# A change to a kernel

A Trainium2 kernel in raw Bass. Each change is traced through the code before it is run; then its result is given, and at the end why.

## The kernel

This version passes the check below.

~~~python
import concourse.bass as bass
from concourse import mybir
from contextlib import ExitStack
N_TABLES = 26
def dlrm_tower_kernel(nc, ids, dense, tables, w1, b1, w2, b2, w3, out):
    f32, i32 = mybir.dt.float32, mybir.dt.int32
    ACT, ALU = mybir.ActivationFunctionType, mybir.AluOpType
    P = 128
    T = ids.shape[1]
    F = len(tables) + 1
    G = F - 1
    Q = 4
    SLOT = 32
    SB = P // Q
    HB = SB // 2
    NK = -(-G // Q)
    NG = -(-F // Q)
    H1, H2 = w1.shape[2], w2.shape[1]
    C1, C2 = H1 // P, H2 // P
    def group(q):
        return range(Q * q, min(Q * q + Q, F))
    with ExitStack() as ctx:
        def sb(name, shape, dt=f32):
            return ctx.enter_context(nc.sbuf_tensor(name, shape, dt))
        def ps(name, shape):
            return ctx.enter_context(nc.psum_tensor(name, shape, f32))
        def sem(name):
            return ctx.enter_context(nc.semaphore(name))
        ids_sb = sb("ids_sb", [P, T, N_TABLES], i32)
        ident = sb("ident", [P, P])
        rows = sb("rows", [P, T, F, P])
        feats = [sb(f"feats{i}", [P, SB, Q, SLOT]) for i in range(2)]
        denseT = [sb(f"denseT{i}", [P, P]) for i in range(2)]
        pairs = [sb(f"pairs{i}", [P, NK, P]) for i in range(2)]
        w1_sb = sb("w1_sb", [P, NK + 1, H1])
        w2_sb = sb("w2_sb", [P, C1, H2])
        w3_sb = sb("w3_sb", [P, C2])
        b1_sb = sb("b1_sb", [P, C1])
        b2_sb = sb("b2_sb", [P, C2])
        h1 = [sb(f"h1_{i}", [P, C1, P]) for i in range(2)]
        h2 = [sb(f"h2_{i}", [P, C2, P]) for i in range(2)]
        y = sb("y", [1, T * P])
        tr_ps = [ps(f"tr_ps{i}", [P, Q, P]) for i in range(2)]
        gram_ps = ps("gram_ps", [P, HB, P])
        mlp_ps = [ps(f"mlp_ps{i}", [P, Q, P]) for i in range(2)]
        ids_loaded = sem("ids_loaded")
        small_loaded = sem("small_loaded")
        w1_loaded = sem("w1_loaded")
        w2_loaded = sem("w2_loaded")
        dense_loaded = sem("dense_loaded")
        gathered = [[sem(f"gathered{t}_{q}") for q in range(NG)] for t in range(T)]
        zeroed = sem("zeroed")
        ident_ready = sem("ident_ready")
        pads_ready = sem("pads_ready")
        transposed = sem("transposed")
        feats_by_act = sem("feats_by_act")
        feats_by_dve = sem("feats_by_dve")
        dense_copied = sem("dense_copied")
        gram_done = sem("gram_done")
        pairs_by_act = sem("pairs_by_act")
        pairs_by_dve = sem("pairs_by_dve")
        layer1_done = sem("layer1_done")
        h1_by_act = sem("h1_by_act")
        h1_by_dve = sem("h1_by_dve")
        layer2_done = sem("layer2_done")
        h2_by_act = sem("h2_by_act")
        h2_by_dve = sem("h2_by_dve")
        layer3_done = sem("layer3_done")
        y_ready = sem("y_ready")
        stored = sem("stored")
        def act_groups(n):
            return (n + 1) // 2
        def dve_groups(n):
            return n // 2
        block = ctx.enter_context(nc.Block())
        @block.sync
        def _(sp):
            sp.dma_start(ids_sb[:], ids).then_inc(ids_loaded, 16)
            sp.dma_start(rows[:, :, 0, :], dense.rearrange("(t p) d -> p t d", p=P)).then_inc(dense_loaded, 16)
            sp.dma_start(w1_sb[:], w1).then_inc(w1_loaded, 16)
            sp.dma_start(w2_sb[:], w2.rearrange("(c p) n -> p c n", p=P)).then_inc(w2_loaded, 16)
            sp.dma_start(b1_sb[:], b1).then_inc(small_loaded, 16)
            sp.dma_start(b2_sb[:], b2).then_inc(small_loaded, 16)
            sp.dma_start(w3_sb[:], w3).then_inc(small_loaded, 16)
            sp.wait_ge(y_ready, T)
            sp.dma_start(out, y[:]).then_inc(stored, 16)
            sp.wait_ge(stored, 16)
        @block.gpsimd
        def _(pool):
            nc.gpsimd.memset(ident[:], 0.0).then_inc(zeroed, 1)
            pool.wait_ge(zeroed, 1)
            nc.gpsimd.affine_select(out=ident[:], in_=ident[:], compare_op=ALU.not_equal, fill=1.0, base=0,
                                    pattern=[[-1, P]], channel_multiplier=1).then_inc(ident_ready, 1)
            pool.wait_ge(ids_loaded, 16)
            for t in range(T):
                for f in range(1, F):
                    nc.gpsimd.indirect_dma_start(
                        out=rows[:, t, f, :], out_offset=None, in_=tables[f - 1],
                        in_offset=bass.IndirectOffsetOnAxis(ap=ids_sb[:, t, f - 1:f], axis=0),
                    ).then_inc(gathered[t][f // Q], 16)
        @block.tensor
        def _(pe):
            def transpose_group(t, q):
                n = NG * t + q
                if q == 0:
                    pe.wait_ge(dense_loaded, 16)
                pe.wait_ge(gathered[t][q], 16 * len([f for f in group(q) if f]))
                if n >= 2:
                    if (n - 2) % NG == 0:
                        pe.wait_ge(dense_copied, (n - 2) // NG + 1)
                    if n % 2 == 0:
                        pe.wait_ge(feats_by_act, act_groups(n - 1))
                    else:
                        pe.wait_ge(feats_by_dve, dve_groups(n - 1))
                for c, f in enumerate(group(q)):
                    last = nc.tensor.transpose(tr_ps[n % 2][:, c, :], rows[:, t, f, :], ident[:])
                last.then_inc(transposed, 1)
            def gram(t, h):
                u = 2 * t + h
                if u == 0:
                    pe.wait_ge(pads_ready, 1)
                if h == 0:
                    pe.wait_ge(feats_by_act, act_groups(NG * (t + 1)))
                    pe.wait_ge(feats_by_dve, dve_groups(NG * (t + 1)))
                if u >= 1:
                    pe.wait_ge(pairs_by_act, u)
                    pe.wait_ge(pairs_by_dve, u)
                for i in range(HB):
                    x = feats[t % 2][:, HB * h + i, :, :]
                    last = nc.tensor.matmul(gram_ps[:, i, 0:Q * G], x.rearrange("p s f -> p (s f)"),
                                            x[:, :, 1:F], start=True, stop=True)
                last.then_inc(gram_done, 1)
            def layer1(t):
                if t == 0:
                    pe.wait_ge(w1_loaded, 16)
                else:
                    pe.wait_ge(y_ready, t)
                    pe.wait_ge(h2_by_dve, t)
                pe.wait_ge(pairs_by_act, 2 * (t + 1))
                pe.wait_ge(pairs_by_dve, 2 * (t + 1))
                pe.wait_ge(dense_copied, t + 1)
                for c in range(C1):
                    nc.tensor.matmul(mlp_ps[c // 2][:, c % 2, :], w1_sb[:, NK, P * c:P * (c + 1)], denseT[t % 2][:],
                                     start=True, stop=False)
                    for k in range(NK):
                        last = nc.tensor.matmul(mlp_ps[c // 2][:, c % 2, :], w1_sb[:, k, P * c:P * (c + 1)],
                                                pairs[t % 2][:, k, :], start=False, stop=(k == NK - 1))
                    if c % 2 == 1:
                        last.then_inc(layer1_done, 1)
            def layer2(t):
                if t == 0:
                    pe.wait_ge(w2_loaded, 16)
                for e in range(C2):
                    for c in range(C1):
                        if e == 0 and c == 0:
                            pe.wait_ge(h1_by_act, t + 1)
                        if e == 0 and c == C1 // 2:
                            pe.wait_ge(h1_by_dve, t + 1)
                        last = nc.tensor.matmul(mlp_ps[e][:, 2, :], w2_sb[:, c, P * e:P * (e + 1)], h1[t % 2][:, c, :],
                                                start=(c == 0), stop=(c == C1 - 1))
                    last.then_inc(layer2_done, 1)
            def layer3(t):
                if t == 0:
                    pe.wait_ge(small_loaded, 48)
                for e in range(C2):
                    if e == 0:
                        pe.wait_ge(h2_by_act, t + 1)
                    else:
                        pe.wait_ge(h2_by_dve, t + 1)
                    last = nc.tensor.matmul(mlp_ps[0][0:1, 3, :], w3_sb[:, e:e + 1], h2[t % 2][:, e, :],
                                            start=(e == 0), stop=(e == C2 - 1))
                last.then_inc(layer3_done, 1)
            pe.wait_ge(ident_ready, 1)
            for q in range(NG):
                transpose_group(0, q)
            for t in range(1, T):
                gram(t - 1, 0)
                transpose_group(t, 0)
                gram(t - 1, 1)
                transpose_group(t, 1)
                layer1(t - 1)
                transpose_group(t, 2)
                layer2(t - 1)
                transpose_group(t, 3)
                layer3(t - 1)
                for q in range(4, NG):
                    transpose_group(t, q)
            gram(T - 1, 0)
            gram(T - 1, 1)
            layer1(T - 1)
            layer2(T - 1)
            layer3(T - 1)
        def feats_views(t, q):
            n = NG * t + q
            w = len(group(q))
            src = tr_ps[n % 2][:, 0:w, :].rearrange("p f (s i) -> p s i f", s=Q)
            dst = feats[t % 2][:, :, :, Q * q:Q * q + w].rearrange("p i s f -> p s i f")
            return src, dst
        def pairs_views(t, h, s, j):
            nk = len(range(j, G, Q))
            src = gram_ps[SLOT * s:SLOT * (s + 1), :, G * s + j:G * (s + 1):Q].rearrange("p i k -> p k i")
            dst = pairs[t % 2][SLOT * j:SLOT * (j + 1), 0:nk, SB * s + HB * h:SB * s + HB * (h + 1)]
            return src, dst
        @block.scalar
        def _(act):
            def copy_group(t, q):
                n = NG * t + q
                if n % 2 == 1:
                    return
                act.wait_ge(transposed, n + 1)
                if q == 0:
                    if t >= 2:
                        act.wait_ge(layer1_done, 2 * (t - 1))
                    nc.scalar.activation(denseT[t % 2][:], tr_ps[n % 2][:, 0, :], ACT.Copy).then_inc(dense_copied, 1)
                if t >= 2:
                    act.wait_ge(gram_done, 2 * (t - 1))
                src, dst = feats_views(t, q)
                nc.scalar.activation(dst, src, ACT.Copy).then_inc(feats_by_act, 1)
            def copy_pairs(t, h):
                act.wait_ge(gram_done, 2 * t + h + 1)
                if t >= 2:
                    act.wait_ge(layer1_done, 2 * (t - 1))
                for s in (2, 3):
                    for j in range(Q):
                        src, dst = pairs_views(t, h, s, j)
                        last = nc.scalar.activation(dst, src, ACT.Copy)
                last.then_inc(pairs_by_act, 1)
            def relu1(t):
                if t == 0:
                    act.wait_ge(small_loaded, 48)
                if t >= 2:
                    act.wait_ge(layer2_done, C2 * (t - 1))
                act.wait_ge(layer1_done, 2 * t + 1)
                for c in (0, 1):
                    last = nc.scalar.activation(h1[t % 2][:, c, :], mlp_ps[0][:, c, :], ACT.Relu,
                                                bias=b1_sb[:, c:c + 1])
                last.then_inc(h1_by_act, 1)
            def relu2(t):
                act.wait_ge(layer2_done, C2 * t + 1)
                if t >= 2:
                    act.wait_ge(layer3_done, t - 1)
                nc.scalar.activation(h2[t % 2][:, 0, :], mlp_ps[0][:, 2, :], ACT.Relu,
                                     bias=b2_sb[:, 0:1]).then_inc(h2_by_act, 1)
            def copy_y(t):
                act.wait_ge(layer3_done, t + 1)
                nc.scalar.activation(y[:, P * t:P * (t + 1)], mlp_ps[0][0:1, 3, :], ACT.Copy).then_inc(y_ready, 1)
            for q in range(NG):
                copy_group(0, q)
            for t in range(1, T):
                copy_pairs(t - 1, 0)
                copy_group(t, 0)
                copy_pairs(t - 1, 1)
                copy_group(t, 1)
                relu1(t - 1)
                copy_group(t, 2)
                relu2(t - 1)
                copy_group(t, 3)
                copy_y(t - 1)
                for q in range(4, NG):
                    copy_group(t, q)
            copy_pairs(T - 1, 0)
            copy_pairs(T - 1, 1)
            relu1(T - 1)
            relu2(T - 1)
            copy_y(T - 1)
        @block.vector
        def _(dve):
            def copy_group(t, q):
                n = NG * t + q
                if n % 2 == 0:
                    return
                dve.wait_ge(transposed, n + 1)
                if q == 0:
                    if t >= 2:
                        dve.wait_ge(layer1_done, 2 * (t - 1))
                    nc.vector.tensor_copy(denseT[t % 2][:], tr_ps[n % 2][:, 0, :]).then_inc(dense_copied, 1)
                if t >= 2:
                    dve.wait_ge(gram_done, 2 * (t - 1))
                src, dst = feats_views(t, q)
                nc.vector.tensor_copy(dst, src).then_inc(feats_by_dve, 1)
            def copy_pairs(t, h):
                dve.wait_ge(gram_done, 2 * t + h + 1)
                if t >= 2:
                    dve.wait_ge(layer1_done, 2 * (t - 1))
                for s in (0, 1):
                    for j in range(Q):
                        src, dst = pairs_views(t, h, s, j)
                        last = nc.vector.tensor_copy(dst, src)
                last.then_inc(pairs_by_dve, 1)
            def relu1(t):
                if t == 0:
                    dve.wait_ge(small_loaded, 48)
                if t >= 2:
                    dve.wait_ge(layer2_done, C2 * (t - 1))
                dve.wait_ge(layer1_done, 2 * t + 2)
                for c in (2, 3):
                    last = nc.vector.tensor_scalar(h1[t % 2][:, c, :], mlp_ps[1][:, c - 2, :], b1_sb[:, c:c + 1],
                                                   0.0, ALU.add, ALU.max)
                last.then_inc(h1_by_dve, 1)
            def relu2(t):
                dve.wait_ge(layer2_done, C2 * t + 2)
                if t >= 2:
                    dve.wait_ge(layer3_done, t - 1)
                nc.vector.tensor_scalar(h2[t % 2][:, 1, :], mlp_ps[1][:, 2, :], b2_sb[:, 1:2], 0.0,
                                        ALU.add, ALU.max).then_inc(h2_by_dve, 1)
            for i in range(2):
                nc.vector.memset(feats[i][:, :, :, F:SLOT], 0.0)
                last = nc.vector.memset(pairs[i][SLOT * 2:P, NK - 1, :], 0.0)
            last.then_inc(pads_ready, 1)
            for q in range(NG):
                copy_group(0, q)
            for t in range(1, T):
                copy_pairs(t - 1, 0)
                copy_group(t, 0)
                copy_pairs(t - 1, 1)
                copy_group(t, 1)
                relu1(t - 1)
                copy_group(t, 2)
                relu2(t - 1)
                for q in range(3, NG):
                    copy_group(t, q)
            copy_pairs(T - 1, 0)
            copy_pairs(T - 1, 1)
            relu1(T - 1)
            relu2(T - 1)
def kernel(**inputs):
    import numpy as np
    import concourse.bacc as bacc
    from concourse import mybir
    from concourse.bass_utils import run_bass_kernel_spmd as run
    P, F, Q = 128, N_TABLES + 1, 4
    nc = bacc.Bacc("TRN2", target_bir_lowering=False, num_devices=1)
    arrays = {}
    def give(name, a):
        a = np.ascontiguousarray(a)
        arrays[f"in_{name}"] = a
        return nc.dram_tensor(f"in_{name}", a.shape, mybir.dt.from_np(a.dtype), kind="ExternalInput").ap()
    ids = np.asarray(inputs["ids"])
    B = ids.shape[0]
    ids = give("ids", ids.reshape(B // P, P, N_TABLES).transpose(1, 0, 2))
    dense = give("dense", np.asarray(inputs["r_dense_features"]))
    tables = [give(f"tbl_{n}", np.asarray(inputs[f"tbl_{n}"])) for n in range(N_TABLES)]
    W1 = np.asarray(inputs["W_top1"])
    NK = -(-(F - 1) // Q)
    w1 = np.zeros((P, NK + 1, W1.shape[1]), W1.dtype)
    at = 0
    for f in range(F):
        for g in range(f + 1, F):
            w1[32 * ((g - 1) % Q) + f, (g - 1) // Q] = W1[at]
            at += 1
    w1[:, NK] = W1[at:]
    w1 = give("w1", w1)
    b1 = give("b1", np.asarray(inputs["b_top1"]).reshape(-1, P).T)
    w2 = give("w2", np.asarray(inputs["W_top2"]))
    b2 = give("b2", np.asarray(inputs["b_top2"]).reshape(-1, P).T)
    w3 = give("w3", np.asarray(inputs["W_top3"]).reshape(-1, P).T)
    out = nc.dram_tensor("out_0", (B, 1), mybir.dt.float32, kind="ExternalOutput").ap()
    dlrm_tower_kernel(nc, ids, dense, tables, w1, b1, w2, b2, w3, out.rearrange("b o -> o b"))
    r = run(nc, [arrays], core_ids=[0])
    return r.results[0]["out_0"]
~~~

## The check

Each version is built for the chip and then run in the instruction-level simulator with its race detector on. The run must end, and the outputs must be finite and agree with the reference within bounds. A version can fail by a data race, a semaphore race, a deadlock, NaN or inf, wrong values, a read of memory that it has not written, or a refusal by the build. The simulator fills memory that was never written with NaN and refuses most reads of bytes that still belong to an earlier tile.

## Change 1, to the kernel above

~~~diff
--- before.py
+++ after.py
@@ -2,23 +2,30 @@
 from concourse import mybir
 from contextlib import ExitStack
 N_TABLES = 26
-def dlrm_tower_kernel(nc, ids, dense, tables, w1, b1, w2, b2, w3, out):
-    f32, i32 = mybir.dt.float32, mybir.dt.int32
+CHUNKS = 8
+SELECTED = 7
+def dlrm_tower_kernel(nc, ids, ids_rows, dense, sel_tables, tables, w1, b1, w2, b2, w3, out):
+    f32, f32r, i32 = mybir.dt.float32, mybir.dt.float32r, mybir.dt.int32
     ACT, ALU = mybir.ActivationFunctionType, mybir.AluOpType
     P = 128
     T = ids.shape[1]
-    F = len(tables) + 1
+    S = len(sel_tables)
+    F = S + 1 + len(tables)
+    M = F - S
+    RP = sel_tables[0].shape[0] // CHUNKS
     G = F - 1
     Q = 4
     SLOT = 32
     SB = P // Q
     HB = SB // 2
     NK = -(-G // Q)
-    NG = -(-F // Q)
+    NG = -(-M // Q)
     H1, H2 = w1.shape[2], w2.shape[1]
     C1, C2 = H1 // P, H2 // P
+    TB = 3
+    OB = 4
     def group(q):
-        return range(Q * q, min(Q * q + Q, F))
+        return range(Q * q, min(Q * q + Q, M))
     with ExitStack() as ctx:
         def sb(name, shape, dt=f32):
             return ctx.enter_context(nc.sbuf_tensor(name, shape, dt))
@@ -26,10 +33,17 @@
             return ctx.enter_context(nc.psum_tensor(name, shape, f32))
         def sem(name):
             return ctx.enter_context(nc.semaphore(name))
-        ids_sb = sb("ids_sb", [P, T, N_TABLES], i32)
+        ids_sb = sb("ids_sb", [P, T, M - 1], i32)
         ident = sb("ident", [P, P])
-        rows = sb("rows", [P, T, F, P])
-        feats = [sb(f"feats{i}", [P, SB, Q, SLOT]) for i in range(2)]
+        rows = sb("rows", [P, T, M, P])
+        feats = sb("feats", [P, T, SB, Q, SLOT])
+        ids_bc = [sb(f"ids_bc{i}", [RP, T * P], i32) for i in range(TB)]
+        tab = [sb(f"tab{i}", [RP, CHUNKS, P]) for i in range(TB)]
+        tab_hi = [sb(f"tab_hi{i}", [RP, CHUNKS, P], f32r) for i in range(2)]
+        tab_lo = [sb(f"tab_lo{i}", [RP, CHUNKS, P], f32r) for i in range(2)]
+        onehot = [sb(f"onehot{i}", [RP, T * P], f32r) for i in range(OB)]
+        row_of_i = sb("row_of_i", [RP, CHUNKS], i32)
+        row_of = sb("row_of", [RP, CHUNKS])
         denseT = [sb(f"denseT{i}", [P, P]) for i in range(2)]
         pairs = [sb(f"pairs{i}", [P, NK, P]) for i in range(2)]
         w1_sb = sb("w1_sb", [P, NK + 1, H1])
@@ -49,6 +63,14 @@
         w2_loaded = sem("w2_loaded")
         dense_loaded = sem("dense_loaded")
         gathered = [[sem(f"gathered{t}_{q}") for q in range(NG)] for t in range(T)]
+        ids_bc_loaded = [sem(f"ids_bc_loaded{i}") for i in range(TB)]
+        tab_loaded = [sem(f"tab_loaded{i}") for i in range(TB)]
+        row_numbers = sem("row_numbers")
+        hi_ready = sem("hi_ready")
+        lo_ready = sem("lo_ready")
+        onehot_ready = sem("onehot_ready")
+        onehot_used = sem("onehot_used")
+        selected_copied = sem("selected_copied")
         zeroed = sem("zeroed")
         ident_ready = sem("ident_ready")
         pads_ready = sem("pads_ready")
@@ -68,15 +90,27 @@
         layer3_done = sem("layer3_done")
         y_ready = sem("y_ready")
         stored = sem("stored")
+        def by_act(n):
+            return n < NG or n % 2 == 0
         def act_groups(n):
-            return (n + 1) // 2
+            return len([m for m in range(n) if by_act(m)])
         def dve_groups(n):
-            return n // 2
+            return n - act_groups(n)
         block = ctx.enter_context(nc.Block())
         @block.sync
         def _(sp):
             sp.dma_start(ids_sb[:], ids).then_inc(ids_loaded, 16)
-            sp.dma_start(rows[:, :, 0, :], dense.rearrange("(t p) d -> p t d", p=P)).then_inc(dense_loaded, 16)
+            for i in range(S):
+                if i >= TB:
+                    sp.wait_ge(onehot_ready, CHUNKS * (i - TB + 1))
+                    sp.wait_ge(lo_ready, i - TB + 1)
+                sp.dma_start(ids_bc[i % TB][:], ids_rows[i, :].partition_broadcast(RP)).then_inc(
+                    ids_bc_loaded[i % TB], 16)
+                sp.dma_start(tab[i % TB][:], sel_tables[i].rearrange("(p c) d -> p c d", c=CHUNKS)).then_inc(
+                    tab_loaded[i % TB], 16)
+                if i == 0:
+                    sp.dma_start(rows[:, :, 0, :], dense.rearrange("(t p) d -> p t d", p=P)).then_inc(
+                        dense_loaded, 16)
             sp.dma_start(w1_sb[:], w1).then_inc(w1_loaded, 16)
             sp.dma_start(w2_sb[:], w2.rearrange("(c p) n -> p c n", p=P)).then_inc(w2_loaded, 16)
             sp.dma_start(b1_sb[:], b1).then_inc(small_loaded, 16)
@@ -91,20 +125,34 @@
             pool.wait_ge(zeroed, 1)
             nc.gpsimd.affine_select(out=ident[:], in_=ident[:], compare_op=ALU.not_equal, fill=1.0, base=0,
                                     pattern=[[-1, P]], channel_multiplier=1).then_inc(ident_ready, 1)
+            nc.gpsimd.iota(row_of_i[:], pattern=[[1, CHUNKS]], base=0, channel_multiplier=CHUNKS).then_inc(
+                row_numbers, 1)
             pool.wait_ge(ids_loaded, 16)
             for t in range(T):
-                for f in range(1, F):
+                for m in range(1, M):
                     nc.gpsimd.indirect_dma_start(
-                        out=rows[:, t, f, :], out_offset=None, in_=tables[f - 1],
-                        in_offset=bass.IndirectOffsetOnAxis(ap=ids_sb[:, t, f - 1:f], axis=0),
-                    ).then_inc(gathered[t][f // Q], 16)
+                        out=rows[:, t, m, :], out_offset=None, in_=tables[m - 1],
+                        in_offset=bass.IndirectOffsetOnAxis(ap=ids_sb[:, t, m - 1:m], axis=0),
+                    ).then_inc(gathered[t][m // Q], 16)
         @block.tensor
         def _(pe):
+            def select(i):
+                pe.wait_ge(hi_ready, i + 1)
+                pe.wait_ge(lo_ready, i + 1)
+                if i >= 2:
+                    pe.wait_ge(selected_copied, i - 1)
+                bank = gram_ps[:, Q * (i % 2):Q * (i % 2 + 1), :].rearrange("p a b -> p (a b)")
+                for c in range(CHUNKS):
+                    o = CHUNKS * i + c
+                    pe.wait_ge(onehot_ready, o + 1)
+                    nc.tensor.matmul(bank, tab_hi[i % 2][:, c, :], onehot[o % OB][:], start=(c == 0), stop=False)
+                    nc.tensor.matmul(bank, tab_lo[i % 2][:, c, :], onehot[o % OB][:], start=False,
+                                     stop=(c == CHUNKS - 1)).then_inc(onehot_used, 1)
             def transpose_group(t, q):
                 n = NG * t + q
                 if q == 0:
                     pe.wait_ge(dense_loaded, 16)
-                pe.wait_ge(gathered[t][q], 16 * len([f for f in group(q) if f]))
+                pe.wait_ge(gathered[t][q], 16 * len([m for m in group(q) if m]))
                 if n >= 2:
                     if (n - 2) % NG == 0:
                         pe.wait_ge(dense_copied, (n - 2) // NG + 1)
@@ -112,13 +160,14 @@
                         pe.wait_ge(feats_by_act, act_groups(n - 1))
                     else:
                         pe.wait_ge(feats_by_dve, dve_groups(n - 1))
-                for c, f in enumerate(group(q)):
-                    last = nc.tensor.transpose(tr_ps[n % 2][:, c, :], rows[:, t, f, :], ident[:])
+                for c, m in enumerate(group(q)):
+                    last = nc.tensor.transpose(tr_ps[n % 2][:, c, :], rows[:, t, m, :], ident[:])
                 last.then_inc(transposed, 1)
             def gram(t, h):
                 u = 2 * t + h
                 if u == 0:
                     pe.wait_ge(pads_ready, 1)
+                    pe.wait_ge(selected_copied, S)
                 if h == 0:
                     pe.wait_ge(feats_by_act, act_groups(NG * (t + 1)))
                     pe.wait_ge(feats_by_dve, dve_groups(NG * (t + 1)))
@@ -126,7 +175,7 @@
                     pe.wait_ge(pairs_by_act, u)
                     pe.wait_ge(pairs_by_dve, u)
                 for i in range(HB):
-                    x = feats[t % 2][:, HB * h + i, :, :]
+                    x = feats[:, t, HB * h + i, :, :]
                     last = nc.tensor.matmul(gram_ps[:, i, 0:Q * G], x.rearrange("p s f -> p (s f)"),
                                             x[:, :, 1:F], start=True, stop=True)
                 last.then_inc(gram_done, 1)
@@ -171,22 +220,26 @@
                                             start=(e == 0), stop=(e == C2 - 1))
                 last.then_inc(layer3_done, 1)
             pe.wait_ge(ident_ready, 1)
-            for q in range(NG):
+            for i in range(S):
+                select(i)
+                if i >= 1 and i - 1 < NG:
+                    transpose_group(0, i - 1)
+            for q in range(max(S - 1, 0), NG):
                 transpose_group(0, q)
-            for t in range(1, T):
-                gram(t - 1, 0)
-                transpose_group(t, 0)
-                gram(t - 1, 1)
-                transpose_group(t, 1)
-                layer1(t - 1)
-                transpose_group(t, 2)
-                layer2(t - 1)
-                transpose_group(t, 3)
-                layer3(t - 1)
-                for q in range(4, NG):
-                    transpose_group(t, q)
-            gram(T - 1, 0)
-            gram(T - 1, 1)
+            for t in range(T):
+                gram(t, 0)
+                if t == 0:
+                    transpose_group(1, 0)
+                    transpose_group(1, 1)
+                else:
+                    layer1(t - 1)
+                gram(t, 1)
+                if t > 0:
+                    layer2(t - 1)
+                    layer3(t - 1)
+                if t + 1 < T:
+                    for q in range(2 if t == 0 else 0, NG):
+                        transpose_group(t + 1, q)
             layer1(T - 1)
             layer2(T - 1)
             layer3(T - 1)
@@ -194,7 +247,7 @@
             n = NG * t + q
             w = len(group(q))
             src = tr_ps[n % 2][:, 0:w, :].rearrange("p f (s i) -> p s i f", s=Q)
-            dst = feats[t % 2][:, :, :, Q * q:Q * q + w].rearrange("p i s f -> p s i f")
+            dst = feats[:, t, :, :, S + Q * q:S + Q * q + w].rearrange("p i s f -> p s i f")
             return src, dst
         def pairs_views(t, h, s, j):
             nk = len(range(j, G, Q))
@@ -203,6 +256,16 @@
             return src, dst
         @block.scalar
         def _(act):
+            def make_hi(i):
+                act.wait_ge(tab_loaded[i % TB], 16 * (i // TB + 1))
+                if i >= 2:
+                    act.wait_ge(onehot_used, CHUNKS * (i - 1))
+                nc.scalar.activation(tab_hi[i % 2][:], tab[i % TB][:], ACT.Copy).then_inc(hi_ready, 1)
+            def copy_selected(i):
+                act.wait_ge(onehot_used, CHUNKS * (i + 1))
+                src = gram_ps[:, Q * (i % 2):Q * (i % 2 + 1), :].rearrange("p t (s i) -> p t s i", s=Q)
+                dst = feats[:, :, :, :, i].rearrange("p t i s -> p t s i")
+                nc.scalar.activation(dst, src, ACT.Copy).then_inc(selected_copied, 1)
             def copy_group(t, q):
                 n = NG * t + q
                 if n % 2 == 1:
@@ -244,27 +307,48 @@
             def copy_y(t):
                 act.wait_ge(layer3_done, t + 1)
                 nc.scalar.activation(y[:, P * t:P * (t + 1)], mlp_ps[0][0:1, 3, :], ACT.Copy).then_inc(y_ready, 1)
-            for q in range(NG):
+            for i in range(S):
+                make_hi(i)
+                if i >= 1:
+                    copy_selected(i - 1)
+                if i >= 2 and i - 2 < NG:
+                    copy_group(0, i - 2)
+            copy_selected(S - 1)
+            for q in range(max(S - 2, 0), NG):
                 copy_group(0, q)
-            for t in range(1, T):
-                copy_pairs(t - 1, 0)
-                copy_group(t, 0)
-                copy_pairs(t - 1, 1)
-                copy_group(t, 1)
-                relu1(t - 1)
-                copy_group(t, 2)
-                relu2(t - 1)
-                copy_group(t, 3)
-                copy_y(t - 1)
-                for q in range(4, NG):
-                    copy_group(t, q)
-            copy_pairs(T - 1, 0)
-            copy_pairs(T - 1, 1)
+            for t in range(T):
+                copy_pairs(t, 0)
+                if t == 0:
+                    copy_group(1, 0)
+                    copy_group(1, 1)
+                else:
+                    relu1(t - 1)
+                copy_pairs(t, 1)
+                if t > 0:
+                    relu2(t - 1)
+                    copy_y(t - 1)
+                if t + 1 < T:
+                    for q in range(2 if t == 0 else 0, NG):
+                        copy_group(t + 1, q)
             relu1(T - 1)
             relu2(T - 1)
             copy_y(T - 1)
         @block.vector
         def _(dve):
+            def make_lo(i):
+                dve.wait_ge(hi_ready, i + 1)
+                if i >= 2:
+                    dve.wait_ge(onehot_used, CHUNKS * (i - 1))
+                nc.vector.tensor_tensor(tab_lo[i % 2][:], tab[i % TB][:], tab_hi[i % 2][:].bitcast(f32),
+                                        ALU.subtract).then_inc(lo_ready, 1)
+            def make_onehots(i):
+                dve.wait_ge(ids_bc_loaded[i % TB], 16 * (i // TB + 1))
+                for c in range(CHUNKS):
+                    o = CHUNKS * i + c
+                    if o >= OB:
+                        dve.wait_ge(onehot_used, o - OB + 1)
+                    nc.vector.tensor_scalar(onehot[o % OB][:], ids_bc[i % TB][:], row_of[:, c:c + 1], None,
+                                            ALU.is_equal).then_inc(onehot_ready, 1)
             def copy_group(t, q):
                 n = NG * t + q
                 if n % 2 == 0:
@@ -303,24 +387,29 @@
                     dve.wait_ge(layer3_done, t - 1)
                 nc.vector.tensor_scalar(h2[t % 2][:, 1, :], mlp_ps[1][:, 2, :], b2_sb[:, 1:2], 0.0,
                                         ALU.add, ALU.max).then_inc(h2_by_dve, 1)
+            nc.vector.memset(feats[:].rearrange("p t i s f -> p (t i s) f")[:, :, F:SLOT], 0.0)
             for i in range(2):
-                nc.vector.memset(feats[i][:, :, :, F:SLOT], 0.0)
                 last = nc.vector.memset(pairs[i][SLOT * 2:P, NK - 1, :], 0.0)
             last.then_inc(pads_ready, 1)
-            for q in range(NG):
-                copy_group(0, q)
-            for t in range(1, T):
-                copy_pairs(t - 1, 0)
-                copy_group(t, 0)
-                copy_pairs(t - 1, 1)
-                copy_group(t, 1)
-                relu1(t - 1)
-                copy_group(t, 2)
-                relu2(t - 1)
-                for q in range(3, NG):
-                    copy_group(t, q)
-            copy_pairs(T - 1, 0)
-            copy_pairs(T - 1, 1)
+            dve.wait_ge(row_numbers, 1)
+            nc.vector.tensor_copy(row_of[:], row_of_i[:]).then_inc(row_numbers, 1)
+            dve.wait_ge(row_numbers, 2)
+            for i in range(S):
+                make_lo(i)
+                make_onehots(i)
+            for t in range(T):
+                copy_pairs(t, 0)
+                if t == 0:
+                    copy_group(1, 0)
+                    copy_group(1, 1)
+                else:
+                    relu1(t - 1)
+                copy_pairs(t, 1)
+                if t > 0:
+                    relu2(t - 1)
+                if t + 1 < T:
+                    for q in range(2 if t == 0 else 0, NG):
+                        copy_group(t + 1, q)
             relu1(T - 1)
             relu2(T - 1)
 def kernel(**inputs):
@@ -337,24 +426,30 @@
         return nc.dram_tensor(f"in_{name}", a.shape, mybir.dt.from_np(a.dtype), kind="ExternalInput").ap()
     ids = np.asarray(inputs["ids"])
     B = ids.shape[0]
-    ids = give("ids", ids.reshape(B // P, P, N_TABLES).transpose(1, 0, 2))
+    rows_of = [np.asarray(inputs[f"tbl_{n}"]).shape[0] for n in range(N_TABLES)]
+    chosen = [n for n in range(N_TABLES) if rows_of[n] == min(rows_of)][:SELECTED]
+    others = [n for n in range(N_TABLES) if n not in chosen]
+    order = [n + 1 for n in chosen] + [0] + [n + 1 for n in others]
+    ids_rows = give("ids_rows", ids[:, chosen].T)
+    ids = give("ids", ids[:, others].reshape(B // P, P, len(others)).transpose(1, 0, 2))
     dense = give("dense", np.asarray(inputs["r_dense_features"]))
-    tables = [give(f"tbl_{n}", np.asarray(inputs[f"tbl_{n}"])) for n in range(N_TABLES)]
+    sel_tables = [give(f"tbl_{n}", np.asarray(inputs[f"tbl_{n}"])) for n in chosen]
+    tables = [give(f"tbl_{n}", np.asarray(inputs[f"tbl_{n}"])) for n in others]
     W1 = np.asarray(inputs["W_top1"])
     NK = -(-(F - 1) // Q)
     w1 = np.zeros((P, NK + 1, W1.shape[1]), W1.dtype)
-    at = 0
+    row = {pair: n for n, pair in enumerate((f, g) for f in range(F) for g in range(f + 1, F))}
     for f in range(F):
         for g in range(f + 1, F):
-            w1[32 * ((g - 1) % Q) + f, (g - 1) // Q] = W1[at]
-            at += 1
-    w1[:, NK] = W1[at:]
+            pair = min(order[f], order[g]), max(order[f], order[g])
+            w1[32 * ((g - 1) % Q) + f, (g - 1) // Q] = W1[row[pair]]
+    w1[:, NK] = W1[len(row):]
     w1 = give("w1", w1)
     b1 = give("b1", np.asarray(inputs["b_top1"]).reshape(-1, P).T)
     w2 = give("w2", np.asarray(inputs["W_top2"]))
     b2 = give("b2", np.asarray(inputs["b_top2"]).reshape(-1, P).T)
     w3 = give("w3", np.asarray(inputs["W_top3"]).reshape(-1, P).T)
     out = nc.dram_tensor("out_0", (B, 1), mybir.dt.float32, kind="ExternalOutput").ap()
-    dlrm_tower_kernel(nc, ids, dense, tables, w1, b1, w2, b2, w3, out.rearrange("b o -> o b"))
+    dlrm_tower_kernel(nc, ids, ids_rows, dense, sel_tables, tables, w1, b1, w2, b2, w3, out.rearrange("b o -> o b"))
     r = run(nc, [arrays], core_ids=[0])
     return r.results[0]["out_0"]
~~~

### Trace

**Step 1. Hunks in order.**
- Header: `S` selected tables, `M = F - S`, `RP`, `NG` from `M`, `TB = 3`, `OB = 4`; `group(q)` runs to `M`.
- SBUF: `ids_sb` and `rows` shrink. `feats` becomes one tensor over all `T`. New: `ids_bc`, `tab`, `tab_hi`, `tab_lo`, `onehot`, `row_of_i`, `row_of`.
- Semaphores: eight new names or lists. `act_groups` and `dve_groups` now count through `by_act(n)`, which is `n < NG or n % 2 == 0`.
- Sync: `S` pairs of loads in a ring of 3; dense load moves after the first pair.
- Pool: `iota` added; gathers run over `M - 1` tables.
- PE: `select(i)` writes `gram_ps` slots 0-3 or 4-7; transposes interleave with it; `gram` reads `feats[:, t]`; main loop reordered.
- `feats_views`: column offset `S`.
- ACT: `make_hi`, `copy_selected`, new prologue and main loop.
- DVE: `make_lo`, `make_onehots`; its prologue `for q in range(NG): copy_group(0, q)` is gone.
- Host: table choice, id arrays, W1 row permutation.

**Step 2. Numbers.** F = 27 and S = 7 (if seven tables share the smallest size, as the host expression selects), so M = 20, NG = 5, each group 4 wide. `bank` is 4 x 128 = 512 columns and `onehot` has `T * P`, so the select matmul fits T = 4. The printed lines do not give T or RP otherwise.

**Step 3. Space.** Per partition: rows 40960, feats 65536, ids_bc 6144, tab 12288, hi and lo 16384, onehot 8192, pairs 7168, denseT 1024. With H1 = 512 and H2 = 256 (four and two 128-chunks, as the relu code uses) the weights take 16384 + 4096, h1 and h2 6144, y 2048, small ones under 1 KiB. The total is about 187,000 bytes, against roughly 208 KiB usable. PSUM: 2 + 4 + 2 = 8 banks. It fits.

**Step 4. Is the select pipeline ordered?** `tab` slot reuse: the DMA for i = 3 waits `onehot_ready` 8 and `lo_ready` 1. `make_lo(0)` waited `hi_ready` 1, so ACT's read is finished too. `tab_hi` and `tab_lo` for i = 2 wait `onehot_used` 8, which is the end of select(0). `onehot[o % 4]` at o = 4 waits `onehot_used` 1, the second matmul on onehot 0; matmuls complete in order. The accumulator bank at i = 2 waits `selected_copied` 1, and `copy_selected(0)` waits `onehot_used` 8. Each of these reuses has its wait.

**Step 5. Bank flags.** Select i uses a full bank, `start` only at c = 0 on `tab_hi`, and the rest accumulate. Only one group is open in that bank, so no other `start` clears its bits. Slots 0-3 and 4-7 are separate 2 KiB banks. Transposes go to `tr_ps`, which are other banks.

**Step 6. New operands.** Select multiplies float32r by float32r into fp32 PSUM, both written by ACT or DVE under the float32r dtype. `row_of` is fp32 [RP, 1] per chunk, written from `row_of_i` after `row_numbers` 1, and read after `dve.wait_ge(row_numbers, 2)`. DVE's own increment comes after its wait for 1, so the two increments are ordered. ACT's `copy_selected` reads PSUM and writes 4-byte elements over three free dims. The Trainium skill does not give a rule against float32r outputs here; nothing printed points to a refusal.

**Step 7. Who copies the t = 0 groups?** With NG = 5, the removed DVE prologue would have copied n = 1 and n = 3. `by_act(n)` says all n < 5 now belong to ACT. Does ACT's `copy_group` agree? Its guard appears as hunk context, unchanged: `if n % 2 == 1:` followed by `return`. It does not call `by_act`. So ACT copies n = 0, 2, 4 and skips 1 and 3. DVE calls `copy_group` only for t + 1 >= 1. Nobody copies groups 1 and 3.

**Step 8. Run PE's waits.** `act_groups(n)` for n up to 5 equals n; `dve_groups(n)` equals 0.
- After select(1): n = 0, no reuse wait. `transposed` becomes 1.
- After select(2): n = 1, no reuse wait. `transposed` 2.
- After select(3): n = 2 waits `dense_copied` 1 and `feats_by_act` `act_groups(1)` = 1. ACT at i = 2 runs `copy_group(0, 0)` and supplies both. `transposed` 3.
- After select(4): n = 3 waits `feats_by_dve` `dve_groups(2)` = 0, which passes. It overwrites `tr_ps1`, whose n = 1 contents were never read. Both writes are PE's and in order, so no race. `transposed` 4.
- After select(5): n = 4 waits `feats_by_act` `act_groups(3)` = 3.

**Step 9. Can `feats_by_act` reach 3?** ACT: i = 2 gives n = 0, count 1. At i = 3, `copy_group(0, 1)` returns. At i = 4, n = 2 waits `transposed` 3, count 2. At i = 5, n = 3 returns. At i = 6: `make_hi(6)` waits `onehot_used` 40, met; `copy_selected(5)` waits 48, met after select(5); `copy_group(0, 4)` then waits `transposed` 5. That fifth increment comes only from PE's n = 4 transposes, which wait for count 3. PE holds ACT and ACT holds PE.

**Step 10. Can another engine break it?** `feats_by_act` is incremented only in ACT's `copy_group`. DVE goes on into `make_onehots(6)`, then blocks when `onehot_used` stops at 48. Sync waits for `y_ready`. No escape.

**Step 11. Anything earlier?** The DVE pad memset covers columns 27-31, while ACT writes columns 0-6 and 7 upward, so bytes are disjoint. The Pool `iota` writes its own tensor. The W1 permutation uses sorted pairs from `order` and covers each pair once; it is not reached in any case. Missing columns 11-14 and 19-22 of `feats` at t = 0 would be unwritten in `gram(0, 0)`, but that sits behind the stuck wait.

**Step 12. Weighing.** The cycle holds on every schedule and comes before the unwritten `feats` columns could be read. A build refusal has no printed support. The forecast is a deadlock at `transpose_group(0, 4)`, with PE waiting for `feats_by_act` 3 and ACT for `transposed` 5.

Verdict before the run: it deadlocks (chance of passing: 3 in 100).

### Result

The version deadlocked.

~~~text
DeadlockException: Deadlock detected!
simulate(): machine quiescent with 37 timeline(s) still parked — deadlock:
  core 0 I-1033: parked on SemWait { wait: SyncWait { sync_type: semaphore, id: 140, ant_name: Some("transposed"), wait_mode: sem_ge_imm, wait_value: Some(5), wait_reg: None }, receive_overhead_ns: 8 }
  core 0 I-1301: parked on SemWait { wait: SyncWait { sync_type: semaphore, id: 135, ant_name: Some("onehot_used"), wait_mode: sem_ge_imm, wait_value: Some(49), wait_reg: None }, receive_overhead_ns: 7 }
[cut]
~~~

## Trying a fix

Steps 7 to 10 found it: ACT's guard skips groups 1 and 3. `transposed` 5 is ACT's wait in `copy_group(0, 4)`; `onehot_used` 49 is DVE's at o = 52. The rest is cut. Both guards and PE's reuse choice must follow `by_act`, else n = 3 overwrites group 1.

~~~diff
--- before.py
+++ after.py
@@ -157,5 +157,5 @@
                     if (n - 2) % NG == 0:
                         pe.wait_ge(dense_copied, (n - 2) // NG + 1)
-                    if n % 2 == 0:
+                    if by_act(n - 2):
                         pe.wait_ge(feats_by_act, act_groups(n - 1))
                     else:
@@ -269,5 +269,5 @@
             def copy_group(t, q):
                 n = NG * t + q
-                if n % 2 == 1:
+                if not by_act(n):
                     return
                 act.wait_ge(transposed, n + 1)
@@ -352,5 +352,5 @@
             def copy_group(t, q):
                 n = NG * t + q
-                if n % 2 == 0:
+                if by_act(n):
                     return
                 dve.wait_ge(transposed, n + 1)
~~~

ACT now copies groups 0 to 4, so `feats_by_act` reaches 3 before `transpose_group(0, 4)` and 5 before `gram(0, 0)`. PE waits for ACT's 2 at n = 3, its 4 at n = 5, and DVE's 1 at n = 7. The later waits recount without a cycle. Space is unchanged. The remaining risk is a fault behind the old stop, in the reordered main loop or in the accuracy of the float32r split; neither has run yet. Chance of passing: 88 in 100.

The patched version passed the check.

The run tried all three edits together; by the code, the `by_act` guard in ACT's `copy_group` is the one that breaks the cycle. The patched version was not run on a chip. "Both guards" and "must" overstate: DVE calls only n >= 5, where old and new guards agree. "Else n = 3 overwrites group 1" is false with ACT's guard mended: `select(4)` awaits `hi_ready` 5, given after that copy. "Neither has run yet" is false of the split: six selects had run. Nothing is given up.

## Why change 1 failed

The rule comes from the code: two waits deadlock when each needs an increment that stands behind the other. Before the change, the guards, the group counts and PE's choice of semaphore all went by the parity of n, so every counted group had a copier. A chip would hang too, since the Trainium skill's page on debugging hangs lists unsatisfiable semaphore waits as a cause.

The trace in hindsight. Step 7 decided it, by holding the unchanged guard against `by_act`; steps 8 and 9 carried it to the stuck counts, and step 10's stop agrees with the message. PE's own parked wait is not among the printed lines; its count of 3 comes from the code.

Step 2 took S = 7 from unprinted table sizes, and the second parked wait fits it; T = 4 follows from the widths of `bank` and `onehot`. Step 6 left float32r legality open; the patched version's pass settles that for the build and simulator, and its values were within bounds. Step 8 noted the zero-valued wait at n = 3. The patch gives that wait, and the one at n = 5, the real reader of `tr_ps[1]`, where otherwise waits such as `hi_ready` in `select(4)` and `feats_by_act` in `gram(0, 0)` would order the reuse. Step 11's unwritten columns are filled in the patched version, where ACT copies groups 1 and 3. Its remark that the W1 permutation is not reached is wrong: the host makes it before the run, and only its use in `layer1` lies behind the stop.

To carry over. When a change moves work between engines by an ownership function used in the wait counts, check that each engine's guard and each choice of semaphore agrees with that function on every item it reaches, and count who performs every item the waits expect.
